# A change to a kernel

A Trainium2 kernel in raw Bass. Each change is traced through the code before it is run; then its result is given, and at the end why.

## The inputs

The reference program's inputs, by name, type and shape:

~~~text
L0_attn_input_states: float32 [2, 512, 512]
L0_attn_in_proj_w: float32 [18560, 512]
L0_attn_conv_w: float32 [10240, 1, 4]
L0_attn_conv_b: float32 [10240]
L0_attn_dt_bias: float32 [128]
L0_attn_A_log: float32 [128]
L0_attn_D: float32 [128]
L0_attn_norm_w: float32 [8192]
L0_attn_out_w: float32 [512, 8192]
L0_ffn_w1: float32 [1376, 512]
L0_ffn_w3: float32 [1376, 512]
L0_ffn_w2: float32 [512, 1376]
L0_ffn_lora_A1: float32 [16, 512]
L0_ffn_lora_B1: float32 [1376, 16]
L0_ffn_lora_A3: float32 [16, 512]
L0_ffn_lora_B3: float32 [1376, 16]
L0_ffn_lora_A2: float32 [16, 1376]
L0_ffn_lora_B2: float32 [512, 16]
~~~

## The kernel

This version passes the check below. Parts that the changes do not touch are left out, as marked.

~~~python
from contextlib import ExitStack
import concourse.bass as bass
from concourse import mybir
F32 = mybir.dt.float32
F32R = mybir.dt.float32r
ALU = mybir.AluOpType
ACT = mybir.ActivationFunctionType
P = 128
BATCH, SEQ, HID = 2, 512, 512
TOK = BATCH * SEQ
KT = HID // P
HEADS, HDIM, GROUPS = 128, 64, 8
# ... lines 13 to 16 left out
CHUNKS = TOK // P
SC = SEQ // P
# ... lines 19 to 25 left out
EPS = 1e-5
FAR = 1.0e38
QUARTERS = 4
QH = GH // QUARTERS
PIECE = KT * P
SQ = 32
QUADS = P // SQ
# ... lines 33 to 77 left out
ACT_ABS, ACT_EXP, ACT_SIG, ACT_LN = (2, 9), (3, 10), (4, 11), (5, 12)
ACT_ECUM = (6, 13)
ACT_CDEC = (8, 15)
def some(n):
    return not isinstance(n, int) or n > 0
def up_part(i):
    return i // UP_TILES, i % UP_TILES // 2, i % 2
def rows_of(m):
    return P if m < FT - 1 else FLAST
def build(nc, x_in, wp_in, ow_in, wdt_in, par_in, dt_bias_in, a_log_in,
          w1_in, w3_in, w2_in, la_in, lb_in, l2_in, out):
    rows_dram = nc.dram_tensor("cum_scratch", (CHUNKS, HEADS, P), F32, kind="Internal").ap()
# ... lines 90 to 95 stand in the diff
            return ctx.enter_context(nc.sbuf_tensor(name, shape, dt))
        def sem(name):
            return ctx.enter_context(nc.semaphore(name))
        x_h, x_l = sb("x_h", [P, KT, TOK], F32R), sb("x_l", [P, KT, TOK], F32R)
        acc = sb("acc", [P, CHUNKS, HID])
        ident, ones = sb("ident", [P, P]), sb("ones", [P, 1])
        ident_r = sb("ident_r", [P, P], F32R)
        minus_half, eps = sb("minus_half", [P, 1]), sb("eps", [P, 1])
        cdecT = sb("cdecT", [P, CHUNKS])
        stats = sb("stats", [P, CHUNKS, 6])
        moments = sb("moments", [P, CHUNKS, 2])
# ... lines 107 to 113 stand in the diff
        def under(name, shape):
            with nc.sbuf_tensor(name, shape, F32) as t:
                return t
        sgT = under("sgT", [P, BATCH, CT, SEQ])
        sgT_r = sc("sgT_r", [P, BATCH, CT, SEQ], F32R)
        x_ch = under("x_ch", [P, BATCH, CT, SEQ])
        x_chr = sc("x_chr", [P, BATCH, CT, SEQ], F32R)
        ow_h = sc("ow_h", [P, CT, HID], F32R)
        ow_raw = under("ow_raw", [P, CT, HID])
        ow_l = sc("ow_l", [P, CT, HID], F32R)
        w_h = sc("w_h", [P, WRING, PIECE], F32R)
# ... lines 125 to 129 left out
        ec_sq = under("ec_sq", [P, QUADS, CT, SQ])
# ... lines 131 to 139 left out
        gT_sq = under("gT_sq", [P, QUADS, CT, SQ])
# ... lines 141 to 192 left out
        expz = fix = late[:, TOK:2 * TOK]
        onep = dA = late[:, 2 * TOK:3 * TOK]
        sigz = late[:, 3 * TOK:4 * TOK]
        rows = x_ch[:, 1, :, :].rearrange("p k t -> p (k t)")
        dtT, elastT, ecumT, ncumT = [rows[:, k * TOK:(k + 1) * TOK] for k in range(4)]
        colsT = [t[:, h * 512:(h + 1) * 512] for t in (xw, state) for h in range(2)]
        wdt_raw = xdt[:, 0:PIECE]
        wdt_h, wdt_l = ow_h[:, CT - 1, :], ow_l[:, CT - 1, :]
        bank = [ctx.enter_context(nc.psum_tensor(f"bank{i}", [P, 512], F32)) for i in range(8)]
        xt_r = [b.bitcast(F32R) for b in bank[2:4]]
        pj, xt, yb, cbb, ob = bank[0:2], bank[2:4], bank[4:6], bank[6], bank[7]
# ... lines 204 to 211 stand in the diff
            return gates[:, c // SC, c % 2 * KT:c % 2 * KT + KT, 0:P]
        def norm_bank(k, c):
            if k == 0:
                return (xt + yb)[c % 4]
            return pj[0] if c == SC - 1 else xt[c % 2 if c < SC else 1]
        x_loaded = [sem(f"x_loaded{i}") for i in range(CHUNKS)]
        small_loaded = sem("small_loaded")
        wdt_loaded = sem("wdt_loaded")
        w_loaded = [sem(f"w_loaded{i}") for i in range(WRING)]
        ow_loaded = [sem(f"ow_loaded{j}") for j in range(CT)]
        unit_loaded = [sem(f"unit_loaded{b}") for b in range(BATCH)]
# ... lines 223 to 243 left out
        x_l_ready = sem("x_l_ready")
# ... lines 245 to 256 left out
        tap0_ready = sem("tap0_ready")
        tap_step = sem("tap_step")
        conv_ready = sem("conv_ready")
        silu_done = sem("silu_done")
        gate_done = sem("gate_done")
        early_gates = sem("early_gates")
        tx_done = sem("tx_done")
        x_turned = sem("x_turned")
        x_stored = [sem(f"x_stored{n}") for n in range(2)]
        x_fetched = sem("x_fetched")
        mt_done = sem("mt_done")
# ... lines 268 to 274 stand in the diff
        s_ready = sem("s_ready")
        xdt_ready = sem("xdt_ready")
        xw_ready = sem("xw_ready")
        xw_h_ready = sem("xw_h_ready")
        xw_l_ready = sem("xw_l_ready")
        z_done = sem("z_done")
        z_scaled = sem("z_scaled")
        b_tok_ready = sem("b_tok_ready")
        b_low_ready = sem("b_low_ready")
        y_ready = sem("y_ready")
        g_half = sem("g_half")
# ... lines 286 to 288 left out
        sum_ready = sem("sum_ready")
        gTh_ready = sem("gTh_ready")
        gTl_ready = sem("gTl_ready")
        mean_ready = sem("mean_ready")
# ... lines 293 to 334 left out
        cols_bank = xt + [ob]
# ... lines 336 to 362 left out
        def stored_no(K):
            return 16 * QUADS * ((K + 1) // 2)
        @block.sync
        def _(sp):
# ... lines 367 to 373 left out
            def load_ow(g, js):
                if some(g):
# ... lines 376 to 384 left out
            def load_decay(g, k, q):
                src = rows_dram[k].rearrange("(n h) t -> n (h t)", h=QH)[g * QUARTERS + q]
                sp.dma_start(decay[:, quarter(q), :].rearrange("p h t -> p (h t)"),
                             src.unsqueeze(0).broadcast_to([P, QH * P])).then_inc(decay_loaded[q], 16)
            def load_ec(g, k):
                for a in range(2):
                    src = ecum_dram[k, a].rearrange("(g n) t -> g (n t)", g=GROUPS)[g]
                    sp.dma_start(ec[a * HDIM:(a + 1) * HDIM, :, :].rearrange("p n t -> p (n t)"),
                                 src.unsqueeze(0).broadcast_to([HDIM, CT * P])).then_inc(ec_loaded, 16)
            def store_x(g, k):
                K = g * CHUNKS + k
                sp.wait_ge(x_turned, K)
                dst = xt_dram[K % 2].rearrange("(b t) (c f) -> c t b f", b=QUADS, c=QUADS)
                for q in range(QUADS):
                    sp.dma_start(dst[q], x_sq_of(k)[q * SQ:(q + 1) * SQ, :, :, :].rearrange("p b n t -> p b (n t)")
                                 ).then_inc(x_stored[K % 2], 16)
            def fetch_x(g, k):
                K = g * CHUNKS + k
# ... lines 403 to 408 stand in the diff
                             ncumT[:, seq(b)].rearrange("p (c t) -> p c t", c=SC)).then_inc(rows_stored, 16)
            def store_ecum(b):
                for a in range(2):
                    dst = ecum_dram.rearrange("c a m t -> a m c t")[a, :, b * SC:(b + 1) * SC, :]
                    src = ecumT[a:P:2, seq(b)].rearrange("p (c t) -> p c t", c=SC)
                    sp.dma_start(dst, src).then_inc(ecum_stored, 16)
            x_t = x_in.rearrange("(c p) n -> c p n", p=P)
            for c in range(CHUNKS):
                sp.dma_start(acc[:, c, :], x_t[c]).then_inc(x_loaded[c], 16)
                if c == SC - 1:
                    sp.dma_start(wdt_raw, wdt_in).then_inc(wdt_loaded, 16)
# ... lines 420 to 484 left out
            KEND = GROUPS * CHUNKS
            def load_up(i):
                _, m, w = up_part(i)
                n = KT * rows_of(m)
                sp.wait_ge(pj_done, up_no(i - WRING + 1))
                sp.dma_start(w_raw[:, i % WRING, 0:n], (w1_in, w3_in)[w][:, m * PIECE:m * PIECE + n]
                             ).then_inc(w_loaded[i % WRING], 16)
            def load_w2(m):
                sp.dma_start(w2_full[m], w2_in[0:rows_of(m), m, :]).then_inc(w2_loaded[m], 16)
            def first_up():
                sp.wait_ge(g_ready, LAST * CHUNKS + SC)
                sp.dma_start(lora[:, 0:LA_COLS], la_in).then_inc(lora_loaded, 16)
                sp.dma_start(lb_raw, lb_in).then_inc(lora_loaded, 16)
                for i in range(WRING - 1):
# ... lines 499 to 508 stand in the diff
                    if k == SC:
# ... lines 510 to 515 stand in the diff
                    load_up(WRING - 1)
                for p in LAST_PAIRS[k]:
                    if k == CHUNKS - 1 and p == LAST_PAIRS[k][-1]:
                        sp.wait_ge(g_ready, KEND)
                        sp.dma_start(b2_raw, l2_in[:, 0:HID]).then_inc(lora2_loaded, 16)
                        sp.dma_start(a2_raw, l2_in[:, HID:HID + FFN]).then_inc(lora2_loaded, 16)
                    load_up(2 * p + WRING)
# ... lines 523 to 528 stand in the diff
                for k in range(CHUNKS):
                    b, c = k // SC, k % SC
# ... lines 531 to 536 stand in the diff
                    if c == 0:
                        gu, bu = following(g, b)
                        if some(K):
                            sp.wait_ge(g_ready, K)
                        load_par(gu, bu)
                        load_unit(gu, bu)
                    if k == 0:
                        if some(g):
                            load_next_w(g - 1, False, 1, TILES - 1)
                            load_ow(g, range(OW_EARLY, OW_EARLY + 2))
                        else:
                            refill(TILES - 1)
                            load_next_w(g, last, b, tiles[0])
                            load_next_w(g, last, b, tiles[1])
                    if more:
# ... lines 552 to 557 stand in the diff
                        store_x(gn, kn)
                    else:
                        fetch_x(gn, kn)
                    if c == 0:
                        sp.wait_ge(x_stored[1], stored_no(K + 1))
                    if more and kn % SC > 0:
                        if some(n_across(gn, kn)):
                            sp.wait_ge(z_scaled, n_across(gn, kn))
                        load_ec(gn, kn)
                    if c == 0 and k > 0:
                        load_next_w(g, last, b - 1, TILES - 1)
# ... lines 569 to 574 stand in the diff
                        load_next_w(g, last, b, tiles[0])
                    if c == SC - 1:
                        fetch_x(gn, kn)
                        store_x(gn, kn + 1)
                    if k == 0 and not first:
                        load_ow(g, range(OW_EARLY + 2, CT))
                    for i in tiles[2 if first else 1:-1]:
                        load_next_w(g, last, b, i)
                    if k == CHUNKS - 1:
# ... lines 584 to 589 stand in the diff
            body(GROUPS - 1, True)
            sp.wait_ge(out_done, 2 * KEND)
            for m in range(W2RING + 1, FT):
                load_w2(m)
            sp.wait_ge(lora2_l_ready, 2)
            load_w2(W2RING)
            for i in range(2 * LAST_PAIRS[CHUNKS - 1][-1] + 2 + WRING, 2 * UP_TILES):
                load_up(i)
            out_t = out.rearrange("(c p) n -> c p n", p=P)
            for c in range(CHUNKS):
                sp.wait_ge(result_ready, c + 1)
                sp.dma_start(out_t[c], acc[:, c, :]).then_inc(out_stored, 16)
            sp.wait_ge(out_stored, 16 * CHUNKS)
        @block.gpsimd
        def _(pool):
            pool.memset(ident[:, :], 0.0).then_inc(pool_step, 1)
            pool.memset(ones[:, :], 1.0).then_inc(pool_step, 1)
            pool.memset(minus_half[:, :], -0.5).then_inc(pool_step, 1)
            pool.memset(eps[:, :], EPS).then_inc(pool_step, 1)
# ... lines 609 to 612 left out
            def norm_inverse(k, c):
                n = k * CHUNKS + c
                pool.wait_ge(moments_ready, n + 1)
                pool.tensor_tensor(inv_std[:, c:c + 1], moments[:, c, 1:2], eps[:, :], ALU.add).then_inc(var_ready, 1)
# ... lines 617 to 656 left out
            def square_sum(g, k):
                K = g * CHUNKS + k
                pool.wait_ge(sq_ready, K + 1)
                pool.tensor_tensor(y[:, 0:4, :], y[:, 0:4, :], y[:, 4:8, :], ALU.add).then_inc(sum_step, 1)
                pool.wait_ge(sum_step, 2 * K + 1)
                pool.tensor_tensor(y[:, 0:2, :], y[:, 0:2, :], y[:, 2:4, :], ALU.add).then_inc(sum_step, 1)
                pool.wait_ge(sum_step, 2 * K + 2)
                pool.tensor_tensor(y[:, 0, :], y[:, 0, :], y[:, 1, :], ALU.add).then_inc(sum_ready, 1)
            def inverse_root(g, k):
                K = g * CHUNKS + k
                pool.wait_ge(mean_ready, K + 1)
                pool.tensor_tensor(rstd[:, :], mean_sq[:, :], minus_half[:, :], ALU.pow).then_inc(rstd_ready, 1)
# ... lines 669 to 730 left out
            def body(g, last):
                for k in range(CHUNKS):
# ... lines 733 to 759 left out
                    if some(g * CHUNKS + k):
# ... lines 761 to 794 left out
        def _(act):
# ... lines 796 to 850 left out
            def copy_b(g, k):
                K = g * CHUNKS + k
                act.wait_ge(mt_done, K + 1)
                act.activation(b_tok_h[:, :], cbb[:, P:2 * P], ACT.Copy).then_inc(b_tok_ready, 1)
            def xw_high(g, k):
                if k % SC == SC - 1:
                    return
                act.wait_ge(xw_ready, n_state(g, k) + 1)
                act.activation(xw_h[:, :], xw[:, :], ACT.Copy).then_inc(xw_h_ready, 1)
            def gT_high(g, k):
                K, b, c = g * CHUNKS + k, k // SC, k % SC
                act.wait_ge(g_ready, K + 1)
                if some(K):
                    act.wait_ge(out_done, 2 * K)
                act.activation(gT_h[:, :, :], sgT[:, b, :, tok(c)], ACT.Copy).then_inc(gTh_ready, 1)
            def square(g, k):
# ... lines 867 to 873 stand in the diff
            for c in range(SC):
                norm_high(0, c)
                if c == 1:
                    act.wait_ge(wdt_loaded, 16)
                    act.activation(wdt_h, wdt_raw, ACT.Copy).then_inc(wdt_h_ready, 1)
            w_high(0, 0, 0)
            def absolute(b):
                act.wait_ge(dt_psum, b + 1)
                act.activation(absz[:, seq(b)], dt_bank[b][:, :], ACT.Abs, bias=dt_bias[:, :]).then_inc(act_head, 1)
            def decayed(b):
                act.wait_ge(dve_head, head_last(b))
# ... lines 885 to 956 left out
            KEND = GROUPS * CHUNKS
# ... lines 958 to 1040 left out
            def body(g, last):
                for k in range(CHUNKS):
# ... lines 1043 to 1085 left out
                    first = not some(g * CHUNKS + k)
                    if first:
# ... lines 1088 to 1093 left out
                    if first:
                        tile(tiles[2:3])
                    copy_b(gn, kn)
                    if k == 0:
                        if not first:
                            ow_high(g, OW_EARLY)
                        ow_high(g, OW_EARLY + 1)
                    if not first:
                        tile(tiles[1:2])
                    exps(gn, kn, 0)
                    if k == 0:
                        if not first:
# ... lines 1106 to 1114 left out
                    if not first:
                        tile(tiles[3:-1])
                    exps(gn, kn, 3)
                    if first:
                        tile(tiles[3:-1])
                    silus()
                    tile(tiles[-1:])
            body(0, False)
            for g in range(1, GROUPS - 1):
                body(g, False)
            body(GROUPS - 1, True)
            up_silu(10)
            norm_high(1, CHUNKS - 1)
            up_high(24)
# ... lines 1129 to 1135 stand in the diff
                up_silu(FT + m)
                for i in range(UP_TILES + 2 * m + LEAD, UP_TILES + 2 * m + LEAD + 2):
                    if i < 2 * UP_TILES:
                        up_high(i)
                if m < W2RING:
                    w2_high(m)
                if 0 < m <= FHID:
                    hid_high(m - 1)
            for m in range(FT):
                if m >= W2RING:
                    w2_high(m)
# ... lines 1147 to 1149 left out
        def _(dve):
# ... lines 1151 to 1169 left out
            def norm_low(k, c):
                dve.wait_ge(x_h_ready, k * CHUNKS + c + 1)
                dve.tensor_tensor(x_l[:, :, tok(c)], norm_bank(k, c)[:, :].rearrange("p (k t) -> p k t", k=KT),
                                  x_h[:, :, tok(c)].bitcast(F32), ALU.subtract).then_inc(x_l_ready, 1)
# ... lines 1174 to 1180 left out
            def step_log(b):
                v = seq(b)
                dve.wait_ge(act_head, ACT_EXP[b])
                step(dve.tensor_scalar(dtT[:, v], dt_bank[b][:, :], dt_bias[:, :], 0.0, ALU.add, ALU.max))
                n = step(dve.tensor_scalar(onep[:, v], expz[:, v], 1.0, None, ALU.add))
                assert n == head_u(b)
                after(n)
                step(dve.scalar_tensor_tensor(out=fix[:, v], in0=onep[:, v], scalar=-1.0, in1=expz[:, v],
                                              op0=ALU.add, op1=ALU.subtract))
            def step_size(b):
# ... lines 1191 to 1195 left out
                n = step(dve.tensor_tensor(dtT[:, v], dtT[:, v], fix[:, v], ALU.add))
                assert n == head_dt(b)
            def step_sums(b):
# ... lines 1199 to 1201 left out
                for c in range(b * SC, (b + 1) * SC):
                    n = step(dve.tensor_tensor_scan(ncumT[:, tok(c)], ones[:, :].broadcast_to([P, P]), dA[:, tok(c)],
                                                    0.0, ALU.mult, ALU.add))
# ... lines 1205 to 1235 left out
            def taps(gu, bu, i):
                u = 2 * gu + bu
                t = tile_at(u, i)[1]
                for s in range(1, TAPS):
# ... lines 1240 to 1244 left out
                    dve.scalar_tensor_tensor(out=conv(bu, t)[:, s:], in0=bank_of(u, i)[:, 0:SEQ - s], scalar=w,
                                             in1=conv(bu, t)[:, s:], op0=ALU.mult, op1=ALU.add
# ... lines 1247 to 1251 left out
            def scale_x(g, k):
# ... lines 1253 to 1255 left out
                if some(K):
# ... lines 1257 to 1263 left out
                if not some(K):
                    for h in range(2):
                        last = dve.tensor_tensor(per_head(xdt[:, half(h)]), per_head(xt[h][:, :]),
# ... lines 1267 to 1269 left out
                xs = xw.rearrange("p (a s n t) -> p a n s t", a=2, s=QUADS // 2, n=CT)
                xd = xdt.rearrange("p (n a s t) -> p a n s t", n=CT, a=2, s=QUADS // 2)
                dts = cols[:, b, DT, c, :].rearrange("p (n a) -> p a n", a=2)
                for a in range(2):
                    by = dts[:, a, :].unsqueeze(2).unsqueeze(3).broadcast_to([P, CT, QUADS // 2, SQ])
                    last = dve.tensor_tensor(xd[:, a, :, :, :], xs[:, a, :, :, :], by, ALU.mult)
                last.then_inc(xdt_ready, 1)
            def turn_x(g, k, K0):
# ... lines 1278 to 1280 left out
                if c == 1:
                    if some(K - 1):
                        dve.wait_ge(z_scaled, n_across(g, k))
                elif some(K0):
                    dve.wait_ge(out_done, 2 * K0)
                dve.transpose(x_sq_of(k).rearrange("p b n t -> p n b t"), x_ch[:, b, :, tok(c)]).then_inc(x_turned, 1)
            def scores(g, k, q):
                K = g * CHUNKS + k
                if q == 0:
                    dve.wait_ge(b_tok_ready, K + 1)
                    dve.tensor_tensor(b_tok_l[:, :], cbb[:, P:2 * P], b_tok_h[:, :].bitcast(F32), ALU.subtract).then_inc(b_low_ready, 1)
                dve.wait_ge(exp_ready, K * QUARTERS + q + 1)
                d = decay[:, quarter(q), :]
                dve.tensor_tensor(d, d, cbb[:, 0:P].unsqueeze(1).broadcast_to([P, QH, P]), ALU.mult).then_inc(s_ready, 1)
# ... lines 1295 to 1304 left out
            def add_skip(g, k):
                K, b, c = g * CHUNKS + k, k // SC, k % SC
                for n in range(CT):
# ... lines 1308 to 1310 left out
                    last = dve.scalar_tensor_tensor(out=ys, in0=x_ch[:, b, n, tok(c)], scalar=par[:, b, D0 + n:D0 + n + 1],
                                                    in1=ys, op0=ALU.mult, op1=ALU.add)
                last.then_inc(y_ready, 1)
            def gated(g, k):
                K, b, c = g * CHUNKS + k, k // SC, k % SC
                if c == 0:
                    dve.wait_ge(gate_done, gate_no(2 * g + b, CT))
                    if K == 0:
                        dve.wait_ge(early_gates, EARLY_GATES // 2)
                dve.wait_ge(y_ready, K + 1)
                for h in range(2):
                    s = sgT[:, b, h * 4:h * 4 + 4, tok(c)]
                    dve.tensor_tensor(s, yb[h][:, :].rearrange("p (n t) -> p n t", n=4), s, ALU.mult
                                      ).then_inc(g_ready if h else g_half, 1)
# ... lines 1325 to 1332 left out
            def add_state(g, k):
# ... lines 1334 to 1336 left out
                dve.wait_ge(st_done, n_state(g, k) + 1)
                if c > 0:
                    dve.wait_ge(state_faded, n_fade(g, k) + 1)
                if isinstance(g, int) and g == 0 and k == 0:
                    dve.wait_ge(cols_stored[2], 16)
                    dve.wait_ge(cols_stored[3], 16)
                for h in range(2):
                    if c > 0:
                        last = dve.tensor_tensor(state[:, half(h)], state[:, half(h)], xt[h][:, :], ALU.add)
                    else:
                        last = dve.tensor_copy(state[:, half(h)], xt[h][:, :])
# ... lines 1348 to 1355 stand in the diff
                dve.wait_ge(rstd_ready, K + 1)
                dve.scalar_tensor_tensor(out=acc[:, k, :], in0=ob[:, :], scalar=rstd[:, 0:1], in1=acc[:, k, :],
                                         op0=ALU.mult, op1=ALU.add).then_inc(acc_ready, 1)
            def copy_cols(b):
                for k in range(KINDS):
                    m = b * KINDS + k
                    dve.wait_ge(cols_psum, m + 1)
                    if m >= 4:
                        dve.wait_ge(cols_stored[m % 4], 16)
                    src = cols_bank[k][:, :].rearrange("p (c g h) -> p g c h", c=SC, g=GROUPS)
                    dst = colsT[m % 4].rearrange("p (g c h) -> p g c h", g=GROUPS, c=SC)
                    dve.tensor_copy(dst, src).then_inc(cols_out, 1)
# ... lines 1368 to 1410 left out
            def merge(m):
# ... lines 1412 to 1414 left out
                dve.tensor_tensor(w2_full[m], w2_full[m], (cbb, ob)[m % 2][0:r, :], ALU.add).then_inc(merged, 1)
# ... lines 1416 to 1422 left out
            def last_chunk(k):
                pairs = LAST_PAIRS[k]
                if k == SC:
                    turn_x(LAST, k + 2, LAST * CHUNKS + k)
                    add_skip(LAST, k)
                    add_state(LAST, k)
                    norm_apply(1, k - 1)
                    gated(LAST, k)
                    norm_low(1, k - 1)
                    scale_x(LAST, k + 1)
                    scale_across(LAST, k + 1)
                    lb_low()
                    low_low(0)
                    for q in range(QUARTERS):
# ... lines 1437 to 1448 stand in the diff
                if k < CHUNKS - 1:
                    scale_x(LAST, k + 1)
                norm_moments(1, k - 1)
                if k < CHUNKS - 1:
# ... lines 1453 to 1458 stand in the diff
                    gate_up(pairs[1])
                    norm_low(1, k - 1)
                else:
                    gate_up(pairs[1])
                    norm_low(1, k - 1)
                    lora2_low()
                    mean_square(LAST, k)
                    accumulate(LAST, k)
                    norm_moments(1, k)
                    norm_apply(1, k)
                    gate_up(pairs[1] + 1)
                    norm_low(1, k)
            def body(g, last):
                for k in range(CHUNKS):
# ... lines 1473 to 1475 left out
                    more, gn, kn = next_chunk(last, g, k)
                    def taps_of(ii):
                        for i in ii:
                            if TILE_ORDER[i][0] == "c":
                                taps(gu, bu, i)
                    if last and b == 1:
                        last_chunk(k)
                        continue
                    late = last and c == SC - 1
                    before = (g, k - 1) if k else (g - 1, CHUNKS - 1)
                    first = not some(g * CHUNKS + k)
# ... lines 1487 to 1492 stand in the diff
                        turn_x(g, k + 2, g * CHUNKS + k)
                    if c == SC - 1:
                        turn_x(gn, kn, g * CHUNKS + k)
                    add_skip(g, k)
                    if first:
                        gated(g, k)
                        add_state(g, k)
# ... lines 1500 to 1507 stand in the diff
                        turn_x(gn, kn + 1, g * CHUNKS + k)
                    if late:
                        norm_low(1, 0)
                        norm_low(1, 1)
                        accumulate(*before)
# ... lines 1513 to 1518 stand in the diff
                        norm_low(1, 2)
                        accumulate(g, k)
                        norm_moments(1, c)
                        continue
                    taps_of(tiles[:1])
                    if k == 0 and not first:
                        for j in range(OW_EARLY // 2):
                            ow_low(g, j)
                    if not first:
                        accumulate(*before)
                    scale_x(gn, kn)
                    if k == 0:
                        for j in range(OW_EARLY + 1 if first else OW_EARLY // 2, OW_EARLY + 2):
# ... lines 1532 to 1541 left out
                    if not first:
# ... lines 1543 to 1568 left out
            for c in range(CHUNKS):
                dve.wait_ge(f_psum, c + 1)
                dve.tensor_tensor(acc[:, c, :], bank[c][:, :], acc[:, c, :], ALU.add).then_inc(result_ready, 1)
        @block.tensor
        def _(pe):
# ... lines 1574 to 1579 left out
            def norm_transpose(k, c):
                pe.wait_ge(xn_ready, k * CHUNKS + c + 1)
                if k == 0 and c >= 4:
                    pe.wait_ge(x_l_ready, c - 3)
                if k == 1 and c == 2:
                    pe.wait_ge(x_l_ready, CHUNKS + 1)
# ... lines 1586 to 1589 left out
                if k == 1 and c > SC:
                    pe.wait_ge(x_l_ready, CHUNKS + c)
# ... lines 1592 to 1594 left out
            def project(gu, bu, i):
                u = 2 * gu + bu
                first = isinstance(u, int) and u == 0
                s = i % WRING
                pe.wait_ge(wl_ready, tile_no(u, i) + 1)
                if first and FIRST_WIDE <= i < FIRST_WIDE + 2:
                    pe.wait_ge(x_l_ready, i + 3)
                else:
                    back = 4 if first and i >= 2 * FIRST_WIDE or isinstance(u, int) and u == 1 and i < 2 else 2
                    if first and FIRST_WIDE + 2 <= i < 2 * FIRST_WIDE:
                        back = 4
                    tu, ti = (u, i - back) if i >= back else (u - 1, TILES + i - back)
                    if some(ti + 1) and (not first or i >= back):
                        kind, t = tile_at(tu, ti)
                        if kind == "c":
                            pe.wait_ge(conv_ready, conv_no(tu, t) + 1)
                        else:
                            pe.wait_ge(gate_done, gate_no(tu, t) + 1)
                split_product(bank_of(u, i)[:, :], [(w_h[:, s, tok(q)], w_l[:, s, tok(q)], x_h[:, q, seq(bu)], x_l[:, q, seq(bu)])
                                                for q in range(KT)]).then_inc(pj_done, 1)
            def turn_first():
                pe.wait_ge(silu_done, conv_no(0, CONV_TILES))
                for n in range(CT):
                    last = pe.transpose(xt_r[n // 4][:, tok(n % 4)], x_chr[:, 0, n, tok(0)], ident_r[:, :])
                last.then_inc(tx_done, 1)
            def match(g, k):
# ... lines 1621 to 1628 stand in the diff
                K, c = g * CHUNKS + k, k % SC
                pe.wait_ge(xdt_ready, K + 1)
                if c > 0:
                    pe.wait_ge(z_scaled, n_across(g, k) + 1)
                elif some(K):
                    pe.wait_ge(g_ready, K)
                else:
                    pe.wait_ge(gate_done, CT)
                for n in range(CT):
                    if n % 2 == 0:
                        pe.wait_ge(s_ready, K * QUARTERS + n // 2 + 1)
                    for a in range(2):
# ... lines 1641 to 1656 left out
                    if n % 4 == 3:
                        last.then_inc(z_done, 1)
            def new_state(g, k):
                K, c = g * CHUNKS + k, k % SC
                if c == SC - 1:
                    return
                pe.wait_ge(b_low_ready, K + 1)
                pe.wait_ge(xw_l_ready, n_state(g, k) + 1)
                if some(n_state(g, k)):
                    pe.wait_ge(state_ready, n_state(g, k))
                else:
# ... lines 1668 to 1675 stand in the diff
            def out_half(g, k, part):
                K, ns = g * CHUNKS + k, range(part * 4, part * 4 + 4)
                def low_weights():
                    for n in ns:
                        last = pe.matmul(ob[:, :], gT_h[:, n, :], ow_l[:, n, :], start=False, stop=(k == 0 and n == CT - 1))
                    return last
                def low_rows():
                    if part == 0:
                        pe.wait_ge(gTl_ready, K + 1)
                    for n in ns:
                        last = pe.matmul(ob[:, :], gT_l[:, n, :], ow_h[:, n, :], start=False, stop=(k > 0 and n == CT - 1))
                    return last
                if part == 0:
                    pe.wait_ge(gTh_ready, K + 1)
                    if some(K):
                        pe.wait_ge(acc_ready, K)
                if k == 0:
                    pe.wait_ge(owh_ready, g * CT + OW_EARLY * (part + 1))
                for n in ns:
                    pe.matmul(ob[:, :], gT_h[:, n, :], ow_h[:, n, :], start=(n == 0), stop=False)
                if k == 0:
                    low_rows()
                    pe.wait_ge(owl_ready, g * CT + OW_EARLY * (part + 1))
                    last = low_weights()
                else:
# ... lines 1701 to 1712 stand in the diff
                dst = dt_bank[b][:, :]
                pe.wait_ge(x_h_ready, SC * (b + 1))
                for q in range(KT):
                    pe.matmul(dst, wdt_h[:, tok(q)], x_h[:, q, seq(b)], start=(q == 0), stop=False)
                pe.wait_ge(wdt_l_ready, 1)
                for q in range(KT):
                    pe.matmul(dst, wdt_l[:, tok(q)], x_h[:, q, seq(b)], start=False, stop=False)
                pe.wait_ge(x_l_ready, SC * (b + 1))
                for q in range(KT):
                    last = pe.matmul(dst, wdt_h[:, tok(q)], x_l[:, q, seq(b)], start=False, stop=(q == KT - 1))
                last.then_inc(dt_psum, 1)
# ... lines 1724 to 1756 left out
            KEND = GROUPS * CHUNKS
            def low_product(b):
# ... lines 1759 to 1763 left out
                pe.wait_ge(x_l_ready, CHUNKS + SC * (b + 1))
# ... lines 1765 to 1780 left out
                split_product(pj[w][0:r, :], terms[KT // 2:], more=True, opens=False)
                if lora:
                    up_lora(i)
            def up_lora(i):
                b, m, w = up_part(i)
                pe.wait_ge(low_l_ready, 2 * b + 2)
                pe.matmul(pj[w][0:rows_of(m), :], lb[m], low[b][w], start=False, stop=True).then_inc(pj_done, 1)
            def second_lora(m):
                if m >= 2:
                    pe.wait_ge(merged, m - 1)
                pe.matmul((cbb, ob)[m % 2][0:rows_of(m), :], a2[m], b2, start=True, stop=True).then_inc(lora_psum, 1)
# ... lines 1792 to 1799 stand in the diff
                    match(LAST, k + 1)
                    norm_transpose(1, k - 1)
                    across(LAST, k + 1)
                    pe.wait_ge(la_l_ready, 1)
                    pe.wait_ge(gate_done, gate_no(2 * GROUPS - 1, CT))
                    low_product(0)
                    out_half(LAST, k, 0)
                    up(t, False)
                    pe.wait_ge(lb_l_ready, 1)
                    up_lora(t)
                    up(t + 1)
# ... lines 1811 to 1819 left out
                    out_half(LAST, k, 0)
                    up(t + 3)
                    out_half(LAST, k, 1)
                    norm_transpose(1, k - 1)
                    up(t + 4)
                    up(t + 5)
                else:
                    up(t)
                    up(t + 1)
                    up(t + 2)
                    norm_transpose(1, k - 1)
# ... lines 1831 to 1837 stand in the diff
            def body(g, last):
                for k in range(CHUNKS):
                    b, c = k // SC, k % SC
                    gu, bu = following(g, b)
                    tiles = slot(last, k)
                    more, gn, kn = next_chunk(last, g, k)
                    def projects(ii):
                        for i in ii:
                            project(gu, bu, i)
                    if last and b == 1:
                        last_chunk(k)
                        continue
                    first = not some(g * CHUNKS + k)
                    if first:
                        projects(tiles[1:2])
# ... lines 1853 to 1860 stand in the diff
                    if not first:
                        if last and c == SC - 1:
                            norm_transpose(1, 0)
                            norm_transpose(1, 1)
                        projects(tiles[:1])
                    if last and c == SC - 1:
                        match(gn, kn)
                        projects(tiles[1:-1])
                    else:
                        match(gn, kn)
                    if c == SC - 1:
                        if not last:
                            projects(tiles[1:])
# ... lines 1874 to 1880 stand in the diff
                    if not first:
                        projects(tiles[1:3])
                    out_half(g, k, 0)
                    if not first:
                        projects(tiles[3:-1])
                    if k == 0:
                        projects(tiles[-1:])
                        out_half(g, k, 1)
                    else:
                        out_half(g, k, 1)
                        projects(tiles[-1:])
            body(0, False)
            for g in range(1, GROUPS - 1):
# ... lines 1894 to 1900 stand in the diff
            pe.wait_ge(g_ready, KEND)
            low_product(1)
            up(UP_TILES, False)
            up(UP_TILES + 1, inner=UP_TILES)
            for m in range(1, FT):
                up(UP_TILES + 2 * m)
                up(UP_TILES + 2 * m + 1)
                if m + 1 < FT:
                    second_lora(m + 1)
            def second(m, c):
                r, t = rows_of(m), m % W2RING
# ... lines 1912 to 1931 left out
def kernel(**inputs):
# ... lines 1933 to 1947 left out
    wp = np.stack([(wx if kind == "c" else wg)[:, t] for kind, t in TILE_ORDER], axis=1)
# ... lines 1949 to 1988 left out
    args = [nc.dram_tensor(k, v.shape, mybir.dt.from_np(v.dtype), kind="ExternalInput").ap() for k, v in arrays.items()]
    args.append(nc.dram_tensor("out", (TOK, HID), F32, kind="ExternalOutput").ap())
# ... lines 1991 to 1993 left out
~~~

## The check

Each version is built for the chip and then run in the instruction-level simulator with its race detector on. The run must end, and the outputs must be finite and agree with the reference within bounds. A version can fail by a data race, a semaphore race, a deadlock, NaN or inf, wrong values, a read of memory that it has not written, or a refusal by the build. The simulator fills memory that was never written with NaN and refuses most reads of bytes that still belong to an earlier tile. The race detector takes semaphore waits and drains, with what follows from them, as order. Queue order serves between TensorE's matmuls and transposes, except in the row-tile case below; on another engine it does not order a compute instruction's write after an earlier compute instruction's read, whatever the distance. It also counts as data races, when nothing orders them, two engines on one PSUM bank and 32-partition quadrant, reads included; two matmuls from different row tiles of one tiling mode into one bank and quadrant; and two Pool instructions in which different Q7 cores both read or both write the same 16 partitions, the cores being counted from each operand's start partition. A wait on an engine's compute instruction covers its earlier compute instructions. Most reads of SBUF or PSUM bytes last written under another tensor's name are refused, padding included.

## Change 1, to the kernel above

~~~diff
--- before.py
+++ after.py
@@ -90,6 +90,7 @@
     ecum_dram = nc.dram_tensor("ecum_scratch", (CHUNKS, 2, HEADS // 2, P), F32, kind="Internal").ap()
     cols_dram = nc.dram_tensor("cols_scratch", (GROUPS, BATCH, P, UNIT_COLS), F32, kind="Internal").ap()
     xt_dram = nc.dram_tensor("xt_scratch", (2, P, GCH), F32, kind="Internal").ap()
+    sq_dram = nc.dram_tensor("sq_scratch", (2, P, QUADS), F32, kind="Internal").ap()
     cdec_dram = nc.dram_tensor("cdec_scratch", (BATCH, GROUPS, GH * SC), F32, kind="Internal").ap()
     with ExitStack() as ctx:
         def sb(name, shape, dt=F32):
@@ -107,7 +108,8 @@
         inv_std = sb("inv_std", [P, CHUNKS])
         dt_bias, a_log, a_pos = sb("dt_bias", [P, 1]), sb("a_log", [P, 1]), sb("a_pos", [P, 1])
         mean_sq, rstd = sb("mean_sq", [P, 1]), sb("rstd", [P, 1])
-        sb("align", [P, 112])
+        sq_part, sq_full = sb("sq_part", [P, QUADS]), sb("sq_full", [P, QUADS])
+        sb("align", [P, 104])
         scan_ctx = ExitStack()
         def sc(name, shape, dt=F32):
             return scan_ctx.enter_context(nc.sbuf_tensor(name, shape, dt))
@@ -204,8 +206,6 @@
         dt_bank = (cbb, ob)
         low_bank = (pj[1], yb[1])
         MIDDLE = (GROUPS - 1) * CHUNKS + SC - 1
-        def total_of(K):
-            return xt[1][:, 0:1] if K == MIDDLE else cbb[:, 2 * P:2 * P + 1]
         def normed(k, c, squares, gates):
             if k == 0:
                 return squares[:, c % 2 * KT:c % 2 * KT + KT, :]
@@ -268,7 +268,11 @@
         in_done = sem("in_done")
         st_done = sem("st_done")
         out_done = sem("out_done")
-        ss_done = sem("ss_done")
+        sq_turned = sem("sq_turned")
+        sq_summed = sem("sq_summed")
+        sq_stored = sem("sq_stored")
+        sq_fetched = sem("sq_fetched")
+        mean_step = sem("mean_step")
         decay_seen = sem("decay_seen")
         mask_ready = sem("mask_ready")
         exp_ready = sem("exp_ready")
@@ -403,6 +407,18 @@
                 sp.wait_ge(x_stored[K % 2], stored_no(K))
                 sp.wait_ge(st_done, n_state(g, k))
                 sp.dma_start(xw[:, :], xt_dram[K % 2]).then_inc(x_fetched, 16)
+            def store_squares(g, k):
+                K = g * CHUNKS + k
+                sp.wait_ge(sq_summed, K + 1)
+                sp.dma_start(sq_dram[K % 2], sq_part[:, :]).then_inc(sq_stored, 16)
+            def fetch_squares(g, k):
+                K = g * CHUNKS + k
+                sp.wait_ge(sq_stored, 16 * (K + 1))
+                if some(K):
+                    sp.wait_ge(mean_ready, K)
+                src = sq_dram[K % 2].rearrange("(c t) b -> b t c", c=QUADS)
+                for q in range(QUADS):
+                    sp.dma_start(sq_full[q * SQ:(q + 1) * SQ, :], src[q], allow_slow_non_contiguous=True).then_inc(sq_fetched, 16)
             def store_rows(b):
                 cs = slice(b * SC, (b + 1) * SC)
                 sp.dma_start(rows_dram[cs].rearrange("c h t -> h c t"),
@@ -499,10 +515,15 @@
                     load_up(i)
             def last_chunk(k):
                 K = LAST * CHUNKS + k
+                if k == CHUNKS - 1:
+                    store_squares(LAST, k - 1)
+                    fetch_squares(LAST, k - 1)
                 if k < CHUNKS - 1:
                     for q in range(QUARTERS):
                         sp.wait_ge(in_done, K * QUARTERS + q + 1)
                         load_decay(LAST, k + 1, q)
+                        if q == 1 and k > SC:
+                            store_squares(LAST, k - 1)
                     if k == SC:
                         store_x(LAST, k + 2)
                     fetch_x(LAST, k + 1)
@@ -510,6 +531,8 @@
                         sp.wait_ge(x_stored[1], stored_no(K + 1))
                     sp.wait_ge(z_scaled, n_across(LAST, k + 1))
                     load_ec(LAST, k + 1)
+                    if k > SC:
+                        fetch_squares(LAST, k - 1)
                     if k == SC + 1:
                         store_x(LAST, k + 2)
                 if k == SC:
@@ -523,6 +546,8 @@
                     load_up(2 * p + 1 + WRING)
                 if k == CHUNKS - 1:
                     sp.wait_ge(in_done, KEND * QUARTERS)
+                    store_squares(LAST, k)
+                    fetch_squares(LAST, k)
                     for m in range(W2RING):
                         load_w2(m)
             def body(g, last):
@@ -531,6 +556,7 @@
                     K = g * CHUNKS + k
                     tiles = slot(last, k)
                     more, gn, kn = next_chunk(last, g, k)
+                    before = (g, k - 1) if k else (g - 1, CHUNKS - 1)
                     if last and b == 1:
                         last_chunk(k)
                         continue
@@ -552,6 +578,8 @@
                         for q in range(QUARTERS):
                             sp.wait_ge(in_done, K * QUARTERS + q + 1)
                             load_decay(gn, kn, q)
+                            if q == 1 and some(K):
+                                store_squares(*before)
                     if c == 0:
                         store_x(g, k + 2)
                     if c == SC - 1:
@@ -569,6 +597,8 @@
                     elif c > 0 and tiles:
                         load_next_w(g, last, b, tiles[0] - 1)
                     first = not some(K)
+                    if not first:
+                        fetch_squares(*before)
                     if c == 1:
                         store_x(g, k + 2)
                     if not first:
@@ -584,6 +614,8 @@
                         load_ow(g + 1, range(OW_EARLY))
                     if last and k == SC - 1:
                         first_up()
+                        store_squares(g, k)
+                        fetch_squares(g, k)
             body(0, False)
             for g in range(1, GROUPS - 1):
                 body(g, False)
@@ -867,7 +899,7 @@
                 K, b, c = g * CHUNKS + k, k // SC, k % SC
                 act.wait_ge(g_ready, K + 1)
                 if some(K):
-                    act.wait_ge(ss_done, K)
+                    act.wait_ge(sq_summed, K)
                 act.activation(y[:, :, :], sgT[:, b, :, tok(c)], ACT.Square, scale=GCH ** -0.5).then_inc(sq_ready, 1)
             act.wait_ge(const_ready, 1)
             act.activation(ident_r[:, :], ident[:, :], ACT.Copy).then_inc(turn_ready, 1)
@@ -1129,7 +1161,7 @@
             up_high(25)
             low_high(1)
             act.wait_ge(out_done, 2 * KEND)
-            act.wait_ge(ss_done, KEND)
+            act.wait_ge(sq_summed, KEND)
             for m in range(FT):
                 if m == 0:
                     act.wait_ge(gTl_ready, KEND)
@@ -1348,8 +1380,19 @@
                 last.then_inc(state_ready, 1)
             def mean_square(g, k):
                 K = g * CHUNKS + k
-                dve.wait_ge(ss_done, K + 1)
-                dve.tensor_scalar(mean_sq[:, :], total_of(K), EPS, None, ALU.add).then_inc(mean_ready, 1)
+                dve.wait_ge(sq_fetched, 16 * QUADS * (K + 1))
+                dve.tensor_reduce(mean_sq[:, :], sq_full[:, :], mybir.AxisListType.X, ALU.add).then_inc(mean_step, 1)
+                dve.wait_ge(mean_step, K + 1)
+                dve.tensor_scalar(mean_sq[:, :], mean_sq[:, :], EPS, None, ALU.add).then_inc(mean_ready, 1)
+            def turn_squares(g, k):
+                K = g * CHUNKS + k
+                dve.wait_ge(sum_ready, K + 1)
+                dve.transpose(y[:, 1, :], y[:, 0, :]).then_inc(sq_turned, 1)
+                dve.wait_ge(sq_turned, K + 1)
+                if some(K):
+                    dve.wait_ge(sq_stored, 16 * K)
+                dve.tensor_reduce(sq_part[:, :], y[:, 1, :].rearrange("p (b t) -> p b t", b=QUADS),
+                                  mybir.AxisListType.X, ALU.add).then_inc(sq_summed, 1)
             def accumulate(g, k):
                 K = g * CHUNKS + k
                 dve.wait_ge(out_done, 2 * K + 2)
@@ -1437,12 +1480,13 @@
                         scores(LAST, k + 1, q)
                     gate_up(pairs[0])
                     return
+                turn_squares(LAST, k - 1)
                 gate_up(pairs[0] - 1)
                 fade(LAST, k)
                 add_skip(LAST, k)
                 add_state(LAST, k)
+                gated(LAST, k)
                 mean_square(LAST, k - 1)
-                gated(LAST, k)
                 if k == SC + 1:
                     turn_x(LAST, k + 2, LAST * CHUNKS + k)
                 accumulate(LAST, k - 1)
@@ -1453,6 +1497,8 @@
                     scale_across(LAST, k + 1)
                 gate_up(pairs[0])
                 norm_apply(1, k - 1)
+                if k == CHUNKS - 1:
+                    turn_squares(LAST, k)
                 if k < CHUNKS - 1:
                     for q in range(QUARTERS):
                         scores(LAST, k + 1, q)
@@ -1487,6 +1533,8 @@
                     if late:
                         norm_apply(1, 0)
                         norm_apply(1, 1)
+                    if not first:
+                        turn_squares(*before)
                     if k != 1:
                         fade(g, k)
                     if c == 0:
@@ -1500,8 +1548,8 @@
                         taps_of(tiles[2:3])
                     else:
                         add_state(g, k)
+                        gated(g, k)
                         mean_square(*before)
-                        gated(g, k)
                     if c == 1:
                         turn_x(g, k + 2, g * CHUNKS + k)
                     if c == SC - 1:
@@ -1513,6 +1561,7 @@
                         norm_moments(1, 2)
                         scale_x(gn, kn)
                         norm_apply(1, 2)
+                        turn_squares(g, k)
                         for q in range(QUARTERS):
                             scores(gn, kn, q)
                         mean_square(g, k)
@@ -1621,8 +1670,6 @@
                 K, b, c = g * CHUNKS + k, k // SC, k % SC
                 if some(K):
                     pe.wait_ge(s_ready, K * QUARTERS)
-                if some(K - 1):
-                    pe.wait_ge(mean_ready, K - 1)
                 pe.transpose(cbb[:, P:2 * P].bitcast(F32R), bcTr[:, b, 0, tok(c)], ident_r[:, :])
                 pe.matmul(cbb[:, 0:P], bcT[:, b, 0, tok(c)], bcT[:, b, 1, tok(c)], start=True, stop=True).then_inc(mt_done, 1)
             def inside(g, k):
@@ -1668,8 +1715,6 @@
                     pe.wait_ge(xdt_ready, 1)
                 if g == GROUPS - 1 and k in (SC, CHUNKS - 2):
                     pe.wait_ge(x_l_ready, CHUNKS + k - 1)
-                if K == MIDDLE + 1:
-                    pe.wait_ge(mean_ready, K)
                 for h in range(2):
                     last = split_product(xt[h][:, :], [(b_tok_h[:, :], b_tok_l[:, :], xw_h[:, half(h)], xw_l[:, half(h)])])
                 last.then_inc(st_done, 1)
@@ -1701,12 +1746,6 @@
                     low_weights()
                     last = low_rows()
                 last.then_inc(out_done, 1)
-            def square_total(g, k):
-                K = g * CHUNKS + k
-                pe.wait_ge(sum_ready, K + 1)
-                if K == MIDDLE:
-                    pe.wait_ge(x_l_ready, CHUNKS + 2)
-                pe.matmul(total_of(K), y[:, 0, :], ones[:, :], start=True, stop=True).then_inc(ss_done, 1)
             pe.wait_ge(const_ready, 1)
             pe.wait_ge(turn_ready, 1)
             def step_product(b):
@@ -1792,8 +1831,6 @@
             def last_chunk(k):
                 t = 2 * LAST_PAIRS[k][0]
                 inside(LAST, k)
-                if k > SC:
-                    square_total(LAST, k - 1)
                 new_state(LAST, k)
                 if k == SC:
                     project(LAST, 1, TILES - 1)
@@ -1831,7 +1868,6 @@
                     up(t + 3)
                     out_half(LAST, k, 0)
                     out_half(LAST, k, 1)
-                    square_total(LAST, k)
                     up(t + 4)
                     up(t + 5)
                     norm_transpose(1, k)
@@ -1853,8 +1889,6 @@
                     inside(g, k)
                     if first:
                         projects(tiles[2:3])
-                    if not first:
-                        square_total(*((g, k - 1) if k else (g - 1, CHUNKS - 1)))
                     new_state(g, k)
                     if first:
                         projects(tiles[3:4])
@@ -1874,7 +1908,6 @@
                         out_half(g, k, 0)
                         if last:
                             norm_transpose(1, 2)
-                            square_total(g, k)
                         out_half(g, k, 1)
                         continue
                     across(gn, kn)
@@ -1894,7 +1927,6 @@
                 body(g, False)
             body(GROUPS - 1, True)
             pe.wait_ge(lora2_l_ready, 2)
-            pe.wait_ge(mean_ready, KEND)
             pe.wait_ge(acc_ready, KEND)
             second_lora(0)
             second_lora(1)
~~~

### Trace

1. Hunks in order.
 - DRAM `sq_dram` (2,128,4).
 - SBUF `sq_part` and `sq_full`, each [128,4]; `align` 112 to 104.
 - `total_of` removed.
 - `ss_done` replaced by `sq_turned`, `sq_summed`, `sq_stored`, `sq_fetched`, `mean_step`.
 - SP helpers `store_squares` and `fetch_squares`, called in `last_chunk` and `body`.
 - ACT `square` and the tail wait on `sq_summed`.
 - DVE: `mean_square` rewritten, `turn_squares` added, `gated` moved ahead of `mean_square`.
 - PE: `square_total` and its calls removed; `mean_ready` waits dropped in `match`, `new_state` and the tail.

2. Space and operands. Added words are 4 + 4 + 104 = 112, the old 112, so 448 bytes either way if tensors pack by bytes. `y` is SBUF fp32, and `dve.transpose` already serves fp32 in `turn_x`. The Trainium skill (VectorE) states that this transpose works on independent 32x32 blocks and that reduction runs along the free dimension; both uses fit. Semaphores grow by four net; the full list is not printed.

3. Values. `y[:, 0, :]` holds channel partition by token. After the block transpose, partition 32a+i, column 32b+j holds channel 32a+j, token 32b+i. The reduce over t gives `sq_part[32a+i, b]`, the sum over channel block a for token 32b+i. In `"(c t) b -> b t c"`, `src[q]` has element [t,c] = row 32c+t, column q, so `sq_full[32q+t, c]` is block c of token 32q+t. Example: token 70 has q=2, t=6, and reads rows 6, 38, 70, 102 of column 2. Adding the four columns gives the whole sum, and EPS follows. The old matmul gave the same total. All 128 partitions are written by four DMAs of 32.

4. Is `y` overwritten early? Pool's last add reads `y[:,1,:]` and signals `sum_ready`; the transpose waits K+1. The reduce waits `sq_turned` K+1. ACT's next square waits `sq_summed` K, which covers reduce K-1 and the transpose before it. The next transpose, writing over what reduce K-1 read, is ordered through ACT, Pool and `sum_ready`. Closed.

5. `sq_part`: reduce K waits `sq_stored >= 16*K`, so stores 0 to K-1 have landed. K=0 has none; K=1 waits 16; K=63 waits 1008. Store K waits `sq_summed` K+1, so two stores are never in flight together. The skill's DMA warning about two transfers sharing one semaphore therefore does not bite here.

6. `sq_full` and `sq_dram`: fetch K waits `sq_stored` 16(K+1) and `mean_ready` K. DVE waits `16*QUADS*(K+1)`: 64 at K=0, 128 at K=1, 4096 at K=63. Fetch K+1 needs `mean_ready` K+1, so the four DMAs of K are the only ones that can raise the count to that value. Store K reuses half K%2 last read by fetch K-2. SP has passed fetch K-1, whose wait on `mean_ready` K-1 proves fetch K-2 complete. Closed.

7. `mean_sq`: the scalar add waits `mean_step` K+1 behind the reduce. The old value's Pool reader finishes before `rstd_ready`, awaited in `accumulate(K-1)` ahead of mean K. Each K is called once: `body` handles K-1, MIDDLE=59 handles both 58 and 59, `last_chunk(4)` returns early, 5 and 6 handle 60 and 61, 7 handles 62 and 63. SP's calls follow the same list.

8. Removed wait in `match`: it guarded the DVE read of `cbb[:,256]`, which is gone. `s_ready K*4` still covers scores K-1, and those follow `b_tok_ready`, so ACT's read of the bank is covered too. Could it have guarded `xt[1]` for `norm_transpose(1,4)` against `add_state(LAST,5)`? `xn_ready` belongs to `norm_apply(1,4)`, which DVE calls after `add_state(LAST,5)`. The line incrementing it is left out, but its place keeps the order if DVE signals it.

9. Removed wait in `new_state` at MIDDLE+1: the guarded read of `xt[1][:,0:1]` is gone. `x_l_ready` 8+3=11 still covers `norm_low(1,2)`. At the tail, `acc_ready KEND` follows the last `mean_ready` on DVE, and `cbb` is no longer read for totals.

10. Deadlock, ordinary body. DVE: turn(K-1), fade, add_skip, add_state, gated, mean(K-1). SP: two `in_done` waits, store(K-1), rest of decay, fetch_x, fetch(K-1). `fetch_x` needs `st_done` of K, which DVE itself needs before mean. Does store(K-1) starve square(K-1) of a decay load? The old PE order put `square_total(K-1)` ahead of `match(K+1)`, so ACT's square had to come before `copy_b(K+1)` and the exps. Closed for decay; weight tiles ahead of square on ACT are left out.

11. `store_x` against the new fetch. At c=1 DVE turns x after mean; SP places fetch before `store_x(g, k+2)`. At c=0 the turn is before mean and SP's store is before fetch. At c=3 the first turn is before mean and its store before fetch, and the second is after on both. `last_chunk(5)` also fetches before storing. The pieces match.

12. MIDDLE: `first_up` waits `g_ready` 60 and up-load waits that reach tile TILES-2, then store(59). DVE has done gated(59) already. PE projects `tiles[1:-1]` before the place where the old total of 59 stood, so that projection did not depend on mean 59. DVE turns 59 before scores(60), which `inside(60)`, `new_state(60)` and `match(61)` are seen to use, all later. No cycle found.

13. Last chunk: SP issues `load_up` for its pairs, then waits `in_done` 256, then stores 63. The loads may wait on PE as far as `up(t+3)`, whose bank is freed by `gate_up(pairs[0])`, ahead of mean 63 on DVE. `turn_squares(63)` needs only gated(63), ACT and Pool. If Pool produced weights for t+3 only after `inverse_root(63)`, a cycle would arise; Pool's order is left out, and nothing printed shows it.

14. The change is balanced in its counts and in SP placement. The riskiest access is fetch 63 feeding mean 63, with DVE's `sq_fetched` 4096 closing the data side; the residue is a hidden cycle around weight tiles. Forecast: it passes, with deadlock the chief alternative.

Verdict before the run: it passes the check (chance of passing: 71 in 100).

### Result

The version passed the check.

## Why change 1 passed

A near version deadlocked:

~~~text
DeadlockException: Deadlock detected!
simulate(): machine quiescent with 48 timeline(s) still parked — deadlock:
  core 0 I-14009: parked on SemWait { wait: SyncWait { sync_type: semaphore, id: 179, ant_name: Some("conv_ready"), wait_mode: sem_ge_imm, wait_value: Some(13), wait_reg: None }, receive_overhead_ns: 29 }
  core 0 I-213: parked on SemWait { wait: SyncWait { sync_type: semaphore, id: 184, ant_name: Some("x_turned"), wait_mode: sem_ge_imm, wait_value: Some(3), wait_reg: None }, receive_overhead_ns: 0 }
[cut]
~~~

From that version to this one:

~~~diff
--- before.py
+++ after.py
@@ -598,8 +598,9 @@
                         load_next_w(g, last, b, tiles[0] - 1)
                     first = not some(K)
+                    if not first:
+                        fetch_squares(*before)
                     if c == 1:
                         store_x(g, k + 2)
                     if not first:
-                        fetch_squares(*before)
                         load_next_w(g, last, b, tiles[0])
                     if c == SC - 1:
~~~

The easiest break is the c == 1 slot, because DVE now waits there for a round trip through SP. DVE issues `mean_square(*before)` and only then `turn_x(g, k + 2, ...)`. At g=0, k=1 the first waits `sq_fetched` 64 for chunk 0, and the second supplies the third `x_turned`, for chunk 3.

SP must therefore issue the fetch before its own wait on that turn. This version does: `fetch_squares(*before)` stands ahead of `if c == 1: store_x(g, k + 2)`. The fetch needs only `sq_stored` 16 here. That store follows `turn_squares`, which DVE issues before the mean.

The near version put `store_x` first. `sp.wait_ge(x_turned, K)` with K=3 then blocks SP, the fetch behind it never issues, DVE stays in `mean_square`, and the third turn never comes. The message shows exactly that wait: `x_turned`, value 3. The `conv_ready` 13 entry is likely a `project` on TensorE waiting for taps queued behind DVE's stall. DVE's own entry is cut from the message.

The deciding rule comes from the code and message: waits on one in-order queue block all later issues, so SP's fetch and store must follow DVE's mean and turn order.

On a chip. No chip run of this version is shown, and a pass in the simulator leaves that open.

The trace in hindsight. Step 11 decided it: it compares `store_x` with the new fetch at c=0, c=1, c=3 and in `last_chunk(5)`, and each matches the code. One statement elsewhere is too narrow: step 13 says that `turn_squares(63)` needs only gated(63), ACT and Pool, but its reduce also waits `sq_stored` 1008, which is store 62. SP issues that store at the start of `last_chunk(7)`, ahead of its loads, so the conclusion stands. Recounted: 64 and 4096 for `sq_fetched`, `x_l_ready` 11, MIDDLE 59, and `in_done` 256 all hold.

Step 14 named fetch 63 as the riskiest access, while the near version broke at fetch 0, beside the third turn. Steps 8, 10, 12 and 13 leaned on left-out lines: the `xn_ready` increment, ACT's weight tiles, `up_no` and Pool's order. The pass settles, for the simulator, the doubts about hidden cycles in 10 and 13 and about `xt[1]` in 8.

To carry over. When a reduction moves from one engine to a store and fetch issued by a DMA queue, compare, for each loop slot, the order of that queue's waits with the order in which the consuming engine waits for the fetch and produces what the queue's other waits need.
